# A change to a kernel

A Trainium2 kernel in raw Bass. Each change is traced through the code before it is run; then its result is given, and at the end why.

## The inputs

From the reference program:

~~~python
kernel_name = 'mk_adaln_d4_jaxref_r8_23a7aa'
~~~

The reference program's inputs, by name, type and shape:

~~~text
L0_attn_x: float32 [16, 256, 128]
L0_attn_wqkv: float32 [3072, 128]
L0_attn_wo: float32 [128, 1024]
L0_attn_q_norm_w: float32 [64]
L0_attn_k_norm_w: float32 [64]
L0_ffn_Wg: float32 [8, 128]
L0_ffn_W1: float32 [8, 256, 128]
L0_ffn_b1: float32 [8, 256]
L0_ffn_W2: float32 [8, 256, 128]
L0_ffn_b2: float32 [8, 256]
L0_ffn_W3: float32 [8, 128, 256]
L0_ffn_b3: float32 [8, 128]
L0_c: float32 [16, 128]
L0_wmod: float32 [128, 768]
L1_attn_emb_weight: float32 [32, 16]
L1_attn_qkv_w: float32 [3072, 128]
L1_attn_o_w: float32 [128, 1024]
L1_ffn_Wq: float32 [128, 128]
L1_ffn_bq: float32 [128]
L1_ffn_Wk: float32 [128, 128]
L1_ffn_bk: float32 [128]
L1_ffn_Wv: float32 [128, 128]
L1_ffn_bv: float32 [128]
L1_ffn_Wo: float32 [128, 128]
L1_ffn_bo: float32 [128]
L1_ffn_gW: float32 [128, 8]
L1_ffn_gb: float32 [8]
L1_ffn_W1: float32 [8, 128, 256]
L1_ffn_b1: float32 [8, 256]
L1_ffn_W2: float32 [8, 256, 128]
L1_ffn_b2: float32 [8, 128]
L1_ffn_ln1_g: float32 [128]
L1_ffn_ln1_b: float32 [128]
L1_ffn_ln2_g: float32 [128]
L1_ffn_ln2_b: float32 [128]
L1_c: float32 [16, 128]
L1_wmod: float32 [128, 768]
L2_attn_qw: float16 [128, 128]
L2_attn_kw: float16 [128, 128]
L2_attn_vw: float16 [128, 128]
L2_attn_ow: float16 [128, 128]
L2_ffn_gate_w: float32 [16, 128]
L2_ffn_gate_b: float32 [16]
L2_ffn_We1: float32 [16, 128, 64]
L2_ffn_be1: float32 [16, 64]
L2_ffn_We2: float32 [16, 64, 128]
L2_ffn_be2: float32 [16, 128]
L2_ffn_We3: float32 [16, 128, 64]
L2_ffn_be3: float32 [16, 64]
L2_ffn_ws1: float32 [128, 128]
L2_ffn_bs1: float32 [128]
L2_ffn_ws2: float32 [128, 128]
L2_ffn_bs2: float32 [128]
L2_ffn_ws3: float32 [128, 128]
L2_ffn_bs3: float32 [128]
L2_c: float32 [16, 128]
L2_wmod: float32 [128, 768]
L3_attn_W_qkv: float32 [128, 384]
L3_attn_b_qkv: float32 [384]
L3_attn_W_out: float32 [128, 128]
L3_attn_b_out: float32 [128]
L3_ffn_W_r: float32 [128, 128]
L3_ffn_W_k: float32 [128, 128]
L3_ffn_W_v: float32 [128, 128]
L3_ffn_mu_r: float32 [128]
L3_ffn_mu_k: float32 [128]
L3_c: float32 [16, 128]
L3_wmod: float32 [128, 768]
~~~

## The kernel

This version passes the check below. Parts that the changes do not touch are left out, as marked.

~~~python
import numpy as np
import concourse.bass as bass
from concourse import mybir
from contextlib import ExitStack
from itertools import cycle
from dataclasses import dataclass
from typing import Callable
F32 = mybir.dt.float32
F16 = mybir.dt.float16
BF16 = mybir.dt.bfloat16
ALU = mybir.AluOpType
ACT = mybir.ActivationFunctionType
# ... lines 13 to 16 left out
        self.sem, self.n = sem, 0
# ... lines 18 to 20 left out
class Bank:
    def __init__(self, t, full, free):
        self.t, self.full, self.free, self.n = t, full, free, 0
    def use(self):
        self.n += 1
        return Use(self.t, self.full, self.free, self.n)
class Use:
    def __init__(self, t, full, free, n):
        self.t, self.full, self.free, self.n, self.before = t, full, free, n, n - 1
@dataclass
class Stage:
    tensor: Callable
    vector: Callable
    scalar: Callable
    gpsimd: Callable
    sync: Callable
@dataclass
class Guest:
    steps: int
    take: Callable
    tensor: Callable
    vector: Callable
    scalar: Callable
    gpsimd: Callable
    sync: Callable
# ... lines 46 to 51 stand in the diff
    return None
def program(nc, dr, out, stages=STAGES):
    ctx = ExitStack()
    with ctx:
        sem = lambda n: ctx.enter_context(nc.semaphore(n))
        NB = 48960
        big = ctx.enter_context(nc.sbuf_tensor("big", [128, NB], F32))
        PALL = ctx.enter_context(nc.psum_tensor("pb", [128, 4096], F32))
        banks = [PALL[:, 512 * i:512 * i + 512] for i in range(8)]
        BK = [Bank(banks[i], sem(f"full{i}"), sem(f"free{i}")) for i in range(8)]
# ... lines 62 to 69 left out
        X = alloc(32 * 128).rearrange("p (t c) -> p t c", c=128)
        IDF = alloc(128)
# ... lines 72 to 78 left out
        WF = alloc(6400)
        WM = alloc(768)
        CT = alloc(16)
        MODS = [alloc(4 * 16).rearrange("p (k b) -> p k b", k=4) for _ in range(2)]
        GA = alloc(16 * 256).rearrange("p (b k) -> p b k", b=16)
# ... lines 84 to 86 left out
        XN = alloc(4 * 128).rearrange("p (k c) -> p k c", k=4)
# ... lines 88 to 109 left out
        st_gates, ld_ga, ld_gf = sem("st_gates"), sem("ld_ga"), sem("ld_gf")
# ... lines 111 to 114 left out
        mean_made = sem("mean_made")
        rstd_made = sem("rstd_made")
        normed_made = sem("normed_made")
# ... lines 118 to 128 left out
        def residual_gpsimd(e, n, tile):
            e.tensor_tensor(X[:, tile, :], X[:, tile, :], TMP[n % 2], ALU.add).then_inc(added, 1)
        def stats_vector(e, own, srcs, k0, signal):
            for i, a in enumerate(srcs):
                e.bn_stats(st[:, k0 + i, :], a).then_inc(own.sem, own.up())
            e.wait_ge(own.sem, own.n)
            for i in range(len(srcs)):
                t = e.bn_aggr(mv[:, k0 + i, :], st[:, k0 + i, :])
            if signal:
                t.then_inc(signal, 1)
        def rstd_gpsimd(e, own, n, k0, signal):
            e.tensor_scalar(rs[:, k0:k0 + n], mv[:, k0:k0 + n, 1], 1e-5, None, ALU.add).then_inc(own.sem, own.up())
            e.wait_ge(own.sem, own.n)
            e.tensor_tensor(rs[:, k0:k0 + n], rs[:, k0:k0 + n], EPS[:, 0:n], ALU.pow).then_inc(signal, 1)
        def by_places(c):
            return [8 * (c % 4) + 2 * i + c // 4 for i in range(4)]
        chunks = [0]
        norms = []
        class Norm:
            def __init__(self, own_v, own_g, mod, which, slots, r0, two_slots=False, tiles=None, same_order=False):
                self.ready = (lambda c: 4 * c + 4) if same_order else (lambda c: max(self.tiles(c)) + 1)
                self.tiles = tiles or (lambda c: range(4 * c, 4 * c + 4))
                self.ov, self.og, self.mod, self.which, self.slots, self.r0 = own_v, own_g, mod, which, slots, r0
                self.c0 = chunks[0]
# ... lines 153 to 156 left out
            def slot(self, c):
                return 4 * (c % 2) if self.two else 0
            def stats(self, e, c, i0=0, i1=4):
                if self.c0 == 0:
                    e.wait_ge(ld_x[c], 16)
                elif i0 == 0:
                    e.wait_ge(added, self.r0 - 32 + self.ready(c))
                stats_vector(e, self.ov, [X[:, self.tiles(c)[i], :] for i in range(i0, i1)], self.slot(c) + i0, mean_made if i1 == 4 else None)
# ... lines 165 to 172 stand in the diff
                        e.wait_ge(s.full, s.n)
                k0 = self.slot(c)
                for i in range(i0, i1):
                    t = e.tensor_scalar(XN[:, i, :], X[:, self.tiles(c)[i], :], mv[:, k0 + i, 0:1], rs[:, k0 + i:k0 + i + 1],
# ... lines 177 to 182 stand in the diff
                if s.before:
                    e.wait_ge(s.free, s.before)
                for i in range(4):
                    t = e.transpose(s.t[:, 128 * i:128 * i + 128], XN[:, i, :], IDF)
                t.then_inc(s.full, 1)
            def modulated(self, e, c, dst):
                s = self.slots["ln", c]
                e.wait_ge(s.full, s.n)
                for i in range(2):
                    b = 2 * c + i
                    src = s.t[:, 256 * i:256 * i + 256]
                    d = dst(i)
                    if len(d.shape) == 3:
# ... lines 196 to 211 stand in the diff
        def start_up():
            def sync(e):
                e.dma_start(CT, dr["c0"]).then_inc(ld_wm, 16)
                e.dma_start(WM, dr["wmod0"]).then_inc(ld_wm, 16)
                for k in range(8):
                    e.dma_start(X[:, 4 * k:4 * k + 4, :], dr["x"][:, 4 * k:4 * k + 4, :]).then_inc(ld_x[k], 16)
                    if k == 0:
                        e.dma_start(IDF, dr["ident"]).then_inc(ld_small, 16)
                        e.dma_start(WA[:, 0:2048], dr["wa0"][:, 0:2048]).then_inc(ld_wq, 16)
                        e.dma_start(wrow, dr["qkn"].partition_broadcast(128)).then_inc(ld_rope, 16)
# ... lines 222 to 228 left out
            def vector(e):
                e.memset(EPS[:, 0:16], -0.5).then_inc(constants_made, 1)
# ... lines 231 to 233 left out
        class Modulation:
# ... lines 235 to 237 left out
            def tensor(self, e, ug, uc):
                e.wait_ge(ld_wm, 32 * (self.k + 1))
                e.wait_ge(silu_made, self.k + 1)
                if uc.before:
                    e.wait_ge(uc.free, uc.before)
                for j, col in enumerate((0, 1, 3, 4) + ((2,) if self.k == 3 else ())):
                    t = mm(e, uc.t[:, 16 * j:16 * j + 16], WM[:, 128 * col:128 * col + 128], self.sc, True, True)
                t.then_inc(uc.full, 1)
                if ug.before:
                    e.wait_ge(ug.free, ug.before)
                for j, col in enumerate((2, 5)):
                    t = mm(e, ug.t[0:16, 128 * j:128 * j + 128], self.sc, WM[:, 128 * col:128 * col + 128], True, True)
                t.then_inc(ug.full, 1)
# ... lines 251 to 253 left out
            def gate(self, e, dst, tmp, src, u):
                own = self.own
                e.tensor_scalar(tmp, src, 0.0, 2.0, ALU.is_ge, ALU.mult)
                e.tensor_scalar(dst, src, -1.0, 0.25, ALU.mult, ALU.max).then_inc(own.sem, own.up())
                e.wait_ge(own.sem, own.n)
                e.tensor_tensor(dst, src, dst, ALU.max).then_inc(u.free, 1)
                e.wait_ge(u.free, u.n)
                return e.scalar_tensor_tensor(out=dst, in0=tmp, scalar=-1.0, in1=dst, op0=ALU.add, op1=ALU.mult)
            def vector(self, e, ug, uc):
                self.vector_shifts(e, uc)
                self.vector_gates(e, ug)
            def vector_shifts(self, e, uc):
                mod = MODS[self.k % 2]
                e.wait_ge(uc.full, uc.n)
                for j in range(4):
                    t = e.tensor_scalar(mod[:, j, :], uc.t[:, 16 * j:16 * j + 16], float(j % 2), None, ALU.add)
                if self.k == 3:
                    self.gate(e, GT, EPS[:, 48:64], uc.t[:, 64:80], uc)
                else:
                    t.then_inc(uc.free, 1)
            def vector_gates(self, e, ug):
                e.wait_ge(ug.full, ug.n)
                self.gate(e, self.gr[0:16, :], self.tmp[0:16, :], ug.t[0:16, 0:256], ug).then_inc(gates_made, 1)
            def sync(self, e):
# ... lines 278 to 284 stand in the diff
            def __init__(self):
                self.m = Modulation(0, big[:, base:base + 16], TMPS, big[:, base + 16:base + 272])
                self.uc, self.ug, self.ut = (BK[i].use() for i in range(3))
            def tensor(self, e):
                self.m.tensor(e, self.ug, self.uc)
# ... lines 290 to 294 left out
            def vector_rest(self, e):
                self.m.vector_gates(e, self.ug)
                e.wait_ge(ld_small, 16)
                e.tensor_copy(IDB, IDF)
                e.tensor_copy(IDX[:, 0:64], IDF[:, 64:128])
                e.tensor_copy(IDX[:, 64:128], IDF[:, 0:64]).then_inc(constants_made, 1)
# ... lines 301 to 312 left out
        pair_scored, pair_maxed, pair_exped, pair_turned = (sem(f"pair_{n}") for n in ("scored", "maxed", "exped", "turned"))
# ... lines 314 to 317 left out
        def wide_attention(layer, opening=None):
            causal = layer == 0
            top[0] = base
            own_v, own_g = Own(sem(f"wide_v{layer}")), Own(sem(f"wide_g{layer}"))
# ... lines 322 to 336 left out
            if causal:
# ... lines 338 to 342 left out
                SS = [alloc(64) for _ in range(3)]
# ... lines 344 to 347 left out
            p0, r0, b0, c0 = 128 * wides[0], residuals[0], 16 * wides[0], 64 * wides[0]
            wides[0] += 1
            residuals[0] += 32
            ring = BK[5:8]
# ... lines 352 to 358 left out
            def take(*key, ring=ring):
                slots[key] = ring[taken[0] % len(ring)].use()
                taken[0] += 1
# ... lines 362 to 391 left out
            norm = Norm(own_v, own_g, MODS[layer % 2], 0, slots, r0)
# ... lines 393 to 399 left out
            def fill(e, s):
                if s.before:
                    e.wait_ge(s.free, s.before)
                return s.t
# ... lines 404 to 416 left out
            def tensor_project(e, a, u):
                if not 0 <= a < 16:
                    return
                if u == 0:
                    norm.wait_made(e, a // 2)
# ... lines 422 to 424 left out
                if causal:
                    qk, tile, half = block(u)
# ... lines 427 to 443 left out
            def tensor_sums(e, t):
                for step, c in posts(t):
                    if step == "turn":
                        s = slots[step, c]
                        e.wait_ge(recip_made, b0 + c + 1)
                        e.transpose(fill(e, s)[0:32, 0:128], RC, IDF).then_inc(s.full, 1)
            def tensor_extra(e, t, a, b, u):
                if 0 <= b < 16 and u in v_at:
                    tensor_v(e, b, v_at.index(u))
                for step, c in posts(t):
                    if step in ("c0", "c1"):
                        qt = int(step[1])
                        s = slots[step, c]
                        e.wait_ge(chunk_scaled, c0 + 4 * c + 4)
# ... lines 458 to 464 left out
            def tensor_v(e, b, n):
                tile, half = n // 2, n % 2
# ... lines 467 to 470 left out
            def scores(e, p):
# ... lines 472 to 479 left out
                bank = [banks[2 * (p % 2) + i] for i in range(2)]
# ... lines 481 to 487 left out
                for qt in range(2):
                    w = 128 if causal and qt == 0 else 256
                    at = 0 if qt == 0 else width - 256
# ... lines 491 to 495 left out
            def turn(e, p):
                e.wait_ge(pair_exped, p0 + p + 1)
                for i in range(2):
                    for blk in range(width // 128):
                        at = width // 128 * i + (blk if causal else 2 * (blk % 2) + blk // 2)
# ... lines 501 to 509 left out
            def value(e, p):
# ... lines 511 to 513 left out
                if p % 2 == 0 and c >= 1:
                    e.wait_ge(chunk_out, c0 + c)
# ... lines 516 to 530 left out
            def tensor(e):
                if causal:
# ... lines 533 to 541 left out
                    for bank, n in settled:
                        e.wait_ge(bank.free, n)
                else:
                    e.wait_ge(ld_bias, 32)
                    for i, s in enumerate(flips):
                        mm(e, fill(e, s)[:, :], FLIP, raw[:, 512 * i:512 * i + 512], True, True).then_inc(s.full, 1)
                    for bank, n in settled:
                        e.wait_ge(bank.free, n)
# ... lines 550 to 564 left out
            def vector_project(e, a, u):
# ... lines 566 to 568 left out
                if causal:
                    N = 8 * a + u
                    qk, tile, half = block(u)
# ... lines 572 to 585 left out
            def vector_squares(e, a, u):
# ... lines 587 to 592 left out
                e.tensor_reduce(SS[a % 3][:, 8 * u:8 * u + 8], h3(SQ[(8 * a + u) % 2]), AXX, ALU.add).then_inc(ssq_made, 1)
# ... lines 594 to 609 left out
            def vector_extra(e, t, a, b, u):
                for step, c in posts(t):
                    if step in ("c0", "c1"):
# ... lines 613 to 615 left out
                        if qt == 0:
                            e.wait_ge(ld_ga, 16 * (layer + 1))
# ... lines 618 to 626 left out
            def vector_v(e, b, n):
                tile, half = n // 2, n % 2
# ... lines 629 to 721 left out
            def scalar_v(e, b, n):
                tile, half = n // 2, n % 2
# ... lines 724 to 743 left out
            def scalar_turn(e, b, u):
                if causal and 0 <= b < 16:
                    qk, tile, half = block(u)
# ... lines 747 to 762 left out
            def exps(e, p):
# ... lines 764 to 769 left out
                for qt in range(2):
                    at = 0 if qt == 0 else width - 256
# ... lines 772 to 817 left out
            def gpsimd_rstd(e, b, qk):
                half = SS[b % 3][:, 32 * qk:32 * qk + 32]
# ... lines 820 to 823 left out
            def gpsimd_tick(e, t, a, b, u):
# ... lines 825 to 840 left out
                for step, c in posts(t):
                    if step in ("scale0", "scale1"):
                        half = int(step[5])
# ... lines 844 to 893 left out
            tail = Guest(4, lambda i: take_tick(128 + left[i], 16, 17, left[i], ring=BK[6:8]),
# ... lines 895 to 921 left out
        def keep_top2(e, own, src, n, E, tri, dst, w1, w2):
# ... lines 923 to 929 left out
            at = own.n
# ... lines 931 to 954 left out
        def moe(k, E, X1=None):
            pairs = k == 2
            own, own_g = Own(sem(f"moe_v{k}")), Own(sem(f"moe_g{k}"))
# ... lines 958 to 1007 left out
            c0 = moe_chunks[0]
# ... lines 1009 to 1015 left out
            def take(ring, *key):
                r = rings[ring]
                slots[key] = r[taken[ring] % len(r)].use()
                taken[ring] += 1
            if k == 0:
                pieces = ["stats", "normed", "turn", "logits", "gate", "spread", "seed"]
                at = {p: i + 1 for i, p in enumerate(pieces)}
            elif k == 1:
                pieces = ["x1", "logits", "gate", "spread", "seed"]
                at = dict(zip(pieces, (0, 1, 3, 6, 7)))
            else:
                pieces = ["stats", "normed", "turn", "logits", "gate", "groups", "top_a", "top_b"]
                at = dict(zip(pieces, (0, 1, 3, 4, 5, 6, 7, 8)))
# ... lines 1029 to 1037 left out
            def steps(t):
                c, u = t // nunit, t % nunit
                found = [(c + ahead, p) for p in pieces if at[p] == u and c + ahead < 8]
                if pairs and t >= 9 and u == 2 and c + ahead - 1 < 8:
                    found = [(c + ahead - 1, "spread")] + found
                return found
# ... lines 1044 to 1050 left out
            tiles = by_places if pairs else lambda c: range(4 * c, 4 * c + 4)
            norm = Norm(own, own_g, MODS[k % 2], 2, slots, r0, tiles=tiles) if X1 is None else None
            def fill(e, s):
                if s.before:
                    e.wait_ge(s.free, s.before)
                return s.t
# ... lines 1057 to 1148 left out
            def tensor(e):
                e.wait_ge(ld_wf, 16 * (k + 1))
                for t in range(T + 2):
                    if t < T:
                        tensor_up(e, t)
                    if t >= 2:
                        tensor_down(e, t - 2)
                    if t < T:
                        for c, p in steps(t):
                            tensor_piece(e, c, p)
                    if t == modulated_at:
                        modulation.tensor(e, slots["gates",], slots["shifts",])
                    if 0 <= tail_at(t) < tail.steps:
                        tail.tensor(e, tail_at(t))
                    if guest and 0 <= t - guests_at < guest.steps:
                        guest.tensor(e, t - guests_at)
# ... lines 1165 to 1495 left out
            own_end = Guest(3, nothing, lambda e, i: None, lambda e, i: vector_finish(e, 7, i + 1), lambda e, i: None,
                            lambda e, i: gpsimd_finish(e, 7, i + 1), own_sync) if k == 1 else None
            tail, guest = yield start, own_end
# ... lines 1499 to 1518 left out
            if guest:
# ... lines 1520 to 1523 left out
                def mem_free(e):
                    if pairs:
                        s = slots["v", 6 * nunit + 7, 0]
                        e.wait_ge(s.free, s.n)
                guest.mem_free = mem_free
            yield Stage(tensor, vector, scalar, gpsimd, sync)
        def fill(e, s):
            if s.before:
                e.wait_ge(s.free, s.before)
            return s.t
# ... lines 1534 to 1564 left out
        SLOT, ROW = 8 * 8 * 256, 8 * 256
# ... lines 1566 to 1573 left out
        class Parts:
# ... lines 1575 to 1591 left out
            def out(self, e, b):
# ... lines 1593 to 1595 left out
                for a in range(3):
                    e.wait_ge(part_made[a], m + 1)
                    for what in range(2):
                        for e2 in range(2):
# ... lines 1600 to 1602 left out
                            dst = bass.AP(dr["parts"].tensor, off, [[256, 64], [3 * SLOT if what == 0 else SLOT, ns], [1, 256]])
# ... lines 1604 to 1646 left out
        def narrow_attention(k):
            place(stack_top)
            own, own_g = Own(sem(f"narrow_v{k}")), Own(sem(f"narrow_g{k}"))
# ... lines 1650 to 1653 left out
            if k == 1:
# ... lines 1655 to 1659 left out
                bias_scaled, q_out = sem("bias_scaled"), sem("q_out")
# ... lines 1661 to 1683 left out
            ring = BK[5:8]
            taken = [0]
            slots = {}
            norm = Norm(own, own_g, MODS[k % 2], 2 if k == 1 else 0, slots, r0)
            last = 128 + 9
            guests_at = 126 if k == 1 else 98
            def steps(t):
                b, i = t // 8 + 2, t % 8
                c = (b + 2 - b % 2) // 2
                found = []
                if b < 16:
                    found += [(b, piece) for at, piece in ((3, "qk0"), (5, "qk1" if causal else "split"),
                                                           (7, "split" if causal else "none"), (7, "v")) if at == i]
                if c < 8:
                    found += [(c, piece) for at, piece in (((2, "normed0"), (4, "normed1"), (7, "turn")) if b % 2 else
                                                           ((2, "stats0"), (4, "stats1"))) if at == i]
                return [f for f in found if f[1] != "none"]
# ... lines 1701 to 1714 left out
            def take(*key, ring=ring):
                slots[key] = ring[taken[0] % len(ring)].use()
                taken[0] += 1
# ... lines 1718 to 1724 left out
            def tensor_piece(e, b, p):
                if p == "turn":
                    norm.turn(e, b)
                elif p in ("qk0", "qk1"):
                    if p == "qk0":
                        norm.wait_made(e, b // 2)
                    s = slots[p, b]
                    bk = fill(e, s)
                    one, two = ((Wq, Wk) if k == 1 else (Wq, Wqs) if p == "qk0" else (Wk, Wks))
                    mm(e, bk[:, 0:256], one, h_of(b), True, True)
                    mm(e, bk[:, 256:512], two, h_of(b), True, True).then_inc(s.full, 1)
                elif p == "v":
                    s = slots[p, b]
                    bk = fill(e, s)
                    h = h_of(b)
                    mm(e, bk[:, 0:128], h[:, 0:128], Wv, True, True)
                    mm(e, bk[:, 128:256], h[:, 128:256], Wv, True, True).then_inc(s.full, 1)
# ... lines 1742 to 1813 left out
            def tensor(e):
                for bank, n in settled:
                    e.wait_ge(bank.free, n)
# ... lines 1817 to 1880 left out
            def vector_piece(e, b, p):
# ... lines 1882 to 1886 left out
                elif p == "qk0" and not causal:
                    s = slots[p, b]
                    bk = empty(e, s)
                    e.wait_ge(q_out, b + 1)
                    e.tensor_scalar(QK[:, 256:512], bk[:, 256:512], bk_, None, ALU.add).then_inc(s.free, 1)
# ... lines 1892 to 1920 left out
            def vector_post(e, step, b):
# ... lines 1922 to 1927 left out
                elif step == "c":
                    s = slots[step, b]
                    bk = empty(e, s)
                    for qt in range(2):
                        n = 2 * b + qt
                        y = bk[:, 128 * qt:128 * qt + 128]
                        if causal:
                            if n == 0:
                                e.wait_ge(ld_ga, 16 * (k + 1))
# ... lines 1937 to 1954 left out
            def vector_hosted(e, i):
                if i == 0:
                    if k == 1:
                        e.wait_ge(ld_wi, 16)
                        e.tensor_scalar(bqs, bq, 8.0 ** -0.5, None, ALU.mult).then_inc(bias_scaled, 1)
# ... lines 1960 to 1967 left out
            def vector(e):
                pads_vector(e, False)
                for t in range(last + 1):
                    if t < 128:
                        rowmax(e, t)
                    if t:
                        for step, b in posts(t - 1):
                            vector_post(e, step, b)
                        for b, piece in steps(t - 1):
                            vector_piece(e, b, piece)
                        if tail_at(t - 1) >= 0:
                            tail.vector(e, tail_at(t - 1))
                        if 0 <= t - 1 - guests_at < guest.steps:
                            guest.vector(e, t - 1 - guests_at)
            def scalar_piece(e, b, p):
                if p == "turn":
                    c = b
                    if c >= 3:
                        s = slots["c", 2 * (c - 3) + 1]
                        e.wait_ge(s.full, s.n)
                    elif c == 0:
                        start.ht_free(e)
                    norm.modulated(e, c, lambda n: HTn[c % 3][:, 256 * n:256 * n + 256])
                elif p == "qk0" and not causal:
                    s = slots[p, b]
                    bk = empty(e, s)
                    if b >= 2:
                        e.wait_ge(part3, parts.b0 + b - 1)
                    act(e, QKB[b % 2][:, 0:256], bk[:, 0:256], ACT.Identity, bqs, 8.0 ** -0.5).then_inc(q_out, 1)
            def scalar_hosted(e, i):
                for b, piece in hosted_step(i):
                    if b == 0 and piece == "qk0" and k == 1:
                        start.mem_free(e)
                        e.wait_ge(bias_scaled, 1)
# ... lines 2002 to 2060 left out
            def gpsimd_post(e, step, b):
                for qt in range(2):
# ... lines 2063 to 2070 left out
                    elif step == "d" and not causal:
                        zb = Z[qt]
                        e.wait_ge(z_normed, n + 1)
                        e.tensor_tensor(zb, zb, LNW[:, 0:128], ALU.mult).then_inc(own_g.sem, own_g.up())
                        e.wait_ge(own_g.sem, own_g.n)
                        e.tensor_tensor(X1a[:, n, :], zb, LNW[:, 128:256], ALU.add).then_inc(x1_made, 1)
# ... lines 2077 to 2121 left out
            own_end = Guest(4, lambda i: [take(step, b, ring=BK[6:8]) for step, b in own_tail(i) if step not in "zd"],
                            tail_do(tensor_post), tail_do(vector_post), tail_do(scalar_post), tail_do(gpsimd_post), nothing)
            tail, guest = yield start, own_end
# ... lines 2125 to 2128 left out
            guest.mem_free = lambda e: e.wait_ge(scored_t, p0 + 112)
            settled = [(b, b.n) for b in BK[0:5]] if k == 2 else []
            for t in range(last):
                for h in neg(t):
                    take("neg", h)
                for step, b in posts(t):
                    if step not in "zd":
                        take(step, b)
                for b, piece in steps(t):
                    take_piece(b, piece)
                if tail_at(t) >= 0:
                    tail.take(tail_at(t))
                if 0 <= t - guests_at < guest.steps:
                    guest.take(t - guests_at)
            yield Stage(tensor, vector, scalar, gpsimd, sync)
        def layer3_attention():
            place(20480)
            own, own_g = Own(sem("layer3_v")), Own(sem("layer3_g"))
            bi = WI[:, 512:643]
            HTF = WA.rearrange("p (i b t) -> p i b t", i=32, b=16)
# ... lines 2149 to 2155 stand in the diff
            def wait_qk(e, g):
                s = slots["qk", g]
                e.wait_ge(s.free, s.n)
            parts = Parts(own_g, p0, 4, wait_qk)
            ring = [BK[6], BK[7], BK[5]]
            taken = [0]
            slots = {}
            norm = Norm(own, own_g, MODS[1], 0, slots, residuals[0], two_slots=True, tiles=by_places, same_order=True)
            def steps(t):
                found = [] if t < 0 else [(t // 4 + ahead, p) for at, p, ahead in ((0, "qk", 3), (1, "split", 3), (2, "v", 2))
                         if at == t % 4 and t // 4 + ahead < 16]
                found += [(4 + (t - first) // 4, p) for first, p in ((2, "stats"), (3, "normed"), (5, "ln"))
                          if t >= first and (t - first) % 4 == 0 and (t - first) // 4 < 4]
                return found
# ... lines 2170 to 2178 left out
            def take(*key, ring=ring):
                slots[key] = ring[taken[0] % len(ring)].use()
                taken[0] += 1
            def y_at(t):
                return [(t - 42) // 6] if t >= 42 and (t - 42) % 6 == 0 and (t - 42) // 6 < 4 else []
            def tensor_piece(e, g, p):
                if p == "ln":
                    norm.turn(e, g)
                if p not in ("qk", "v"):
                    return
                if p == "qk" and g in (0, 8):
                    norm.wait_made(e, 3 if g == 0 else 7)
                s = slots[p, g]
                bk = fill(e, s)
                if p == "qk":
                    h = HTF[:, 2 * g:2 * g + 2, :, :].rearrange("p i b t -> p (i b t)")
                    mm(e, bk[:, 0:256], Wq, h, True, True)
                    mm(e, bk[:, 256:512], Wk, h, True, True).then_inc(s.full, 1)
                else:
                    for i in range(2):
                        t = mm(e, bk[:, 128 * i:128 * i + 128], HTF[:, 2 * g + i, :, :].rearrange("p b t -> p (b t)"), Wv, True, True)
                    t.then_inc(s.full, 1)
# ... lines 2201 to 2235 left out
            def value(e, u):
                g, it, half = u // 4, u // 2, u % 2
# ... lines 2238 to 2259 left out
            def tensor_y(e, c):
                s, v = slots["y", c], slots["c", 16 * (c // 4) + 15]
                e.wait_ge(v.free, v.n)
                bk = fill(e, s)
                for i, ti in enumerate(by_places(c)):
                    x = e.transpose(bk[:, 128 * i:128 * i + 128], YT[:, ti // 2, 128 * (ti % 2):128 * (ti % 2) + 128], IDF)
                x.then_inc(s.full, 1)
            def tensor(e):
                for bank, n in settled:
                    e.wait_ge(bank.free, n)
                for t in range(last):
# ... lines 2271 to 2283 left out
                    for step, it in posts(t):
# ... lines 2285 to 2291 left out
                        elif step == "a":
                            v = slots["back", it]
                            e.wait_ge(v.free, v.n)
                            e.transpose(fill(e, s)[:, 0:128], OSN[it % 2], IDF).then_inc(s.full, 1)
                        else:
                            a = slots["a", it]
                            e.wait_ge(a.free, a.n)
                            mm(e, fill(e, s)[:, 0:128], Wo, OTB[it % 2][:, 0:128], True, True).then_inc(s.full, 1)
# ... lines 2300 to 2305 left out
            def rowmax(e, u):
                it, half = u // 2, u % 2
# ... lines 2308 to 2313 left out
            def vector_piece(e, g, p):
# ... lines 2315 to 2322 left out
                if p == "qk":
                    e.wait_ge(q_out, g + 1)
                    e.tensor_scalar(QKB[g % 2][:, 256:512], bk[:, 256:512], bi[:, 1:2], None, ALU.add).then_inc(s.free, 1)
# ... lines 2326 to 2332 left out
            def vector_post(e, step, it):
# ... lines 2334 to 2339 left out
                elif step == "c":
                    s = slots[step, it]
                    bk = empty(e, s)
                    e.scalar_tensor_tensor(out=YT[:, :, 8 * it:8 * it + 8],
                                           in0=bk[:, 0:128].rearrange("p (b t) -> p b t", b=16), scalar=bi[:, 2:3],
                                           in1=GT.unsqueeze(2).to_broadcast([128, 16, 8]),
                                           op0=ALU.add, op1=ALU.mult).then_inc(s.free, 1)
            def vector_hosted(e, i):
                if i == 0:
                    e.wait_ge(ld_wi, 48)
                    e.tensor_scalar(bqs, bi[:, 0:1], 8.0 ** -0.5, None, ALU.mult).then_inc(bias_scaled, 1)
# ... lines 2351 to 2361 stand in the diff
                    for step, it in posts(t - 1):
                        vector_post(e, step, it)
                    for g, p in steps(t - 1):
                        if p in ("qk", "v"):
                            vector_piece(e, g, p)
                    for c in y_at(t - 1):
                        vector_y(e, c)
# ... lines 2369 to 2379 left out
            def scalar_piece(e, g, p):
                if p == "ln":
                    turned_back(e, g)
                if p != "qk":
                    return
                s = slots[p, g]
                bk = empty(e, s)
                if g >= 2:
                    e.wait_ge(part3, parts.b0 + g - 1)
                act(e, QKB[g % 2][:, 0:256], bk[:, 0:256], ACT.Identity, bqs, 8.0 ** -0.5).then_inc(q_out, 1)
            def scalar_hosted(e, i):
                for g, p in hosted_step(i):
                    if g == 0 and p == "qk":
                        start.mem_free(e)
                        e.wait_ge(bias_scaled, 1)
# ... lines 2395 to 2457 left out
                parts.out(e, 2)
            def sync(e):
                for g in range(3, 16):
                    parts.out(e, g)
# ... lines 2462 to 2479 stand in the diff
                e.wait_ge(o_out, o0 + 32)
# ... lines 2481 to 2487 stand in the diff
                for it in neg(t):
                    take("neg", it)
                for step, it in posts(t):
                    take(step, it)
                for g, p in steps(t):
                    if p in ("qk", "v", "ln"):
                        take(p, g)
                for c in y_at(t):
                    take("y", c)
                if 0 <= t - guests_at < guest.steps:
                    guest.take(t - guests_at)
            yield Stage(tensor, vector, scalar, gpsimd, sync)
        def layer3_mix():
            own, own_g = Own(sem("mix_v")), Own(sem("mix_g"))
            WR, WK, WV = (WF[:, 128 * i:128 * i + 128] for i in range(3))
            mu, om = WF[:, 384:386], WF[:, 386:388]
            WR1, WR0, WK1, WK0 = (WF[:, 512 + 128 * i:640 + 128 * i] for i in range(4))
            HP = [WF[:, 1024 + 516 * i:1540 + 516 * i].rearrange("p (i t) -> p i t", i=4) for i in range(4)]
            KA = [WF[:, 3088 + 512 * i:3600 + 512 * i] for i in range(2)]
            RR = [WF[:, 4112 + 512 * i:4624 + 512 * i] for i in range(2)]
            v4 = lambda a: a.rearrange("p (i c) -> p i c", i=4)
# ... lines 2509 to 2514 stand in the diff
            def places_of(a, c):
# ... lines 2516 to 2529 stand in the diff
                s = slots[p, c]
                if p == "val":
                    if c < 4:
                        e.wait_ge(gated_weights, c + 1)
                    e.wait_ge(squared, c + 1)
                    bk = fill(e, s)
                    for i in range(4):
                        x = mm(e, bk[:, 128 * i:128 * i + 128], KA[c % 2][:, 128 * i:128 * i + 128], GWV[:, 4 * (c % 4) + i, :], True, True)
                    x.then_inc(s.full, 1)
                    return
                if c == 0 and p == "key":
                    e.wait_ge(folded, 4)
                norm.wait_made(e, c)
                bk, h = fill(e, s), HP[c % 4]
# ... lines 2544 to 2555 left out
            def vector_stats(e, c):
                start.x_ready(e, c)
                norm.stats(e, c)
            def vector_add(e, c):
                s, g, r, xs = slots["val", c], slots["gate", c], RR[c % 2], places_of(X, c)
                e.wait_ge(g.free, g.n)
                bk = empty(e, s)
                e.tensor_tensor(r, r, bk[:, :], ALU.mult).then_inc(s.free, 1)
                e.wait_ge(s.free, s.n)
# ... lines 2565 to 2571 stand in the diff
                    if c >= 2:
                        v = slots["val", c - 2]
                        e.wait_ge(v.full, v.n)
                    act(e, KA[c % 2], bk[:, :], ACT.Relu).then_inc(s.free, 1)
                    e.wait_ge(s.free, s.n)
                    act(e, KA[c % 2], KA[c % 2], ACT.Square).then_inc(squared, 1)
                elif p == "gate":
                    s = slots["gate", c]
# ... lines 2580 to 2583 left out
                    if c < 4:
                        act(e, HP[c][:, :, 0:1], HP[c][:, :, 128:129], ACT.Copy).then_inc(opened, 1)
            def store(e, c):
                e.wait_ge(mixed, c + 1)
                e.dma_start(places_of(out, c), places_of(X, c)).then_inc(st_out, 16)
            def tensor_hosted(e, i):
                for c, p in hosted_step(i):
# ... lines 2591 to 2597 stand in the diff
                    e.wait_ge(ld_wf, 64)
                    e.tensor_scalar(om, mu, -1.0, 1.0, ALU.mult, ALU.add).then_inc(shares_made, 1)
                    for h in HP:
                        x = e.memset(h[:, :, 0:1], 0.0)
                    x.then_inc(padded, 1)
                for c, p in hosted_step(i):
                    if p == "stats":
                        vector_stats(e, c)
                    elif p == "normed":
                        norm.normed(e, c)
# ... lines 2608 to 2610 left out
            def gpsimd_hosted(e, i):
                for c, p in hosted_step(i):
                    if p == "rstd":
                        norm.rstd(e, c)
                if i == 2:
                    e.wait_ge(shares_made, 1)
                    for j, W, one, rest in ((0, WR, WR1, WR0), (1, WK, WK1, WK0)):
                        e.tensor_scalar(one, W, mu[:, j:j + 1], None, ALU.mult).then_inc(folded, 1)
# ... lines 2619 to 2659 stand in the diff
                    store(e, c)
                e.wait_ge(st_out, 128)
            ring = cycle(BK[0:5])
# ... lines 2663 to 2675 stand in the diff
            e.dma_start(WA[:, 0:4096], dr["wa1"]).then_inc(ld_wa, 16)
            e.dma_start(WI, dr["wi"]).then_inc(ld_wi, 16)
            e.dma_start(CT, dr["c1"]).then_inc(ld_wm, 16)
            e.dma_start(WM, dr["wmod1"]).then_inc(ld_wm, 16)
# ... lines 2680 to 2685 left out
        ends = [next(part) for part in parts]
# ... lines 2687 to 2749 left out
    S = sin[:, ch].T * np.where(c8 % 2 == 0, -1.0, 1.0)[:, None]
# ... lines 2751 to 2804 left out
def kernel(**inputs):
# ... lines 2806 to 2810 left out
    feed, dr = {}, {}
    for n, a in arrays.items():
        feed[f"in_{n}"] = np.ascontiguousarray(a)
        dr[n] = nc.dram_tensor(f"in_{n}", a.shape, mybir.dt.from_np(a.dtype), kind="ExternalInput").ap()
    dr["parts"] = nc.dram_tensor("parts", (4, 2, 128, 8, 256), BF16, kind="Internal").ap()
    dr["comb"] = nc.dram_tensor("comb", (3, 16, 512), F32, kind="Internal").ap()
    dr["gates"] = nc.dram_tensor("gates", (16, 256), F32, kind="Internal").ap()
    dr["recip"] = nc.dram_tensor("recip", (2, 32, 128), F32, kind="Internal").ap()
    dr["scratch"] = nc.dram_tensor("scratch", (16, 512), F32, kind="Internal").ap()
# ... lines 2820 to 2823 left out
~~~

## The check

Each version is built for the chip and then run in the instruction-level simulator with its race detector on. The run must end, and the outputs must be finite and agree with the reference within bounds. A version can fail by a data race, a semaphore race, a deadlock, NaN or inf, wrong values, a read of memory that it has not written, or a refusal by the build. The simulator fills memory that was never written with NaN and refuses most reads of bytes that still belong to an earlier tile.

## Change 1, to the kernel above

~~~diff
--- before.py
+++ after.py
@@ -46,6 +46,7 @@
     ht_free: Callable = None
     mem_free: Callable = None
     x_ready: Callable = None
+    half_ready: Callable = None
     bank: Callable = None
     vector_first: Callable = None
 def nothing(e):
@@ -165,8 +166,8 @@
             def rstd(self, e, c):
                 e.wait_ge(mean_made, self.c0 + c + 1)
                 rstd_gpsimd(e, self.og, 4, self.slot(c), rstd_made)
-            def normed(self, e, c, i0=0, i1=4):
-                if i0 == 0:
+            def normed(self, e, c, i0=0, i1=4, half=None):
+                if i0 == 0 and not half:
                     e.wait_ge(rstd_made, self.c0 + c + 1)
                     if c or self.last:
                         s = self.slots["ln", c - 1] if c else self.last.slots["ln", 7]
@@ -177,6 +178,8 @@
                                         ALU.subtract, ALU.mult)
                 if i1 == 4:
                     t.then_inc(normed_made, 1)
+                elif half:
+                    t.then_inc(half, 1)
             def turn(self, e, c):
                 s = self.slots["ln", c]
                 e.wait_ge(normed_made, self.c0 + c + 1)
@@ -196,16 +199,18 @@
                         src = src.rearrange("p (i t) -> p i t", i=d.shape[1])
                     t = act(e, d, src, ACT.Identity, self.mod[:, self.which, b:b + 1], self.mod[:, self.which + 1, b:b + 1])
                 t.then_inc(s.free, 1)
-            def modulated_tiles(self, e, c, dst):
+            def modulated_tiles(self, e, c, dst, i0=0, i1=4):
                 s = self.slots["ln", c]
-                e.wait_ge(s.full, s.n)
-                for i, tile in enumerate(self.tiles(c)):
+                if i1 == 4:
+                    e.wait_ge(s.full, s.n)
+                for i, tile in list(enumerate(self.tiles(c)))[i0:i1]:
                     b, d = tile // 2, dst(i)
                     src = s.t[:, 128 * i:128 * i + 128]
                     if len(d.shape) == 3:
                         src = src.rearrange("p (i t) -> p i t", i=d.shape[1])
                     t = act(e, d, src, ACT.Identity, self.mod[:, self.which, b:b + 1], self.mod[:, self.which + 1, b:b + 1])
-                t.then_inc(s.free, 1)
+                if i1 == 4:
+                    t.then_inc(s.free, 1)
             def wait_made(self, e, c):
                 s = self.slots["ln", c]
                 e.wait_ge(s.free, s.n)
@@ -278,7 +283,8 @@
                 e.wait_ge(gates_made, self.k + 1)
                 e.dma_start(dr["gates"], self.gr[0:16, :]).then_inc(st_gates, 16)
                 e.wait_ge(st_gates, 16 * (self.k + 1))
-                e.dma_start(GA[:, :, 0:128], dr["gates"][:, 0:128].partition_broadcast(128)).then_inc(ld_ga, 16)
+                of = slice(128, 256) if self.k == 3 else slice(0, 128)
+                e.dma_start(GA[:, :, 0:128], dr["gates"][:, of].partition_broadcast(128)).then_inc(ld_ga, 16)
         def second_gates(e, k):
             e.dma_start(GA[:, :, 128:256], dr["gates"][:, 128:256].partition_broadcast(128)).then_inc(ld_gf, 16)
         class Opening:
@@ -2149,7 +2155,7 @@
             YT = X1A.rearrange("p (b t) -> p b t", b=16)
             OV = [alloc(512) for _ in range(2)]
             bqs = bqs1
-            bias_scaled, q_out = sem("bias_scaled3"), sem("q_out3")
+            bias_scaled, q_out, half_added = sem("bias_scaled3"), sem("q_out3"), sem("half_added")
             Wq, Wk, Wv, Wo = (WI[:, 128 * i:128 * i + 128] for i in range(4))
             p0, h0, v0, o0 = pairs_n[0], negs_n[0], valued_n[0], outs_n[0]
             lag, last, guests_at = 4, 64 + 9, 42
@@ -2351,11 +2357,12 @@
                     ones_vector(e)
                 for g, p in hosted_step(i):
                     vector_piece(e, g, p)
-            def vector_y(e, c):
+            def vector_y(e, c, i0=0, i1=4):
                 s = slots["y", c]
                 bk = empty(e, s)
-                xs = X[:, 8 * (c % 4):8 * (c % 4) + 8, :].rearrange("p (i h) c -> p i h c", h=2)[:, :, c // 4, :]
-                e.tensor_tensor(xs, xs, bk[:, :].rearrange("p (i c) -> p i c", i=4), ALU.add).then_inc(s.free, 1)
+                xs = X[:, 8 * (c % 4):8 * (c % 4) + 8, :].rearrange("p (i h) c -> p i h c", h=2)[:, i0:i1, c // 4, :]
+                t = e.tensor_tensor(xs, xs, bk[:, :].rearrange("p (i c) -> p i c", i=4)[:, i0:i1, :], ALU.add)
+                t.then_inc(s.free if i1 == 4 else half_added, 1)
             def vector(e):
                 pads_vector(e, True)
                 for t in range(last):
@@ -2462,18 +2469,19 @@
                     parts.back(e, g - 1)
                     if g == 6:
                         e.wait_ge(gated, 96)
-                        second_gates(e, 3)
                         e.dma_start(WF[:, 0:dr["wf3"].shape[1]], dr["wf3"]).then_inc(ld_wf, 16)
                 parts.back(e, 15)
                 guest.sync(e)
             start = Guest(15, lambda i: [take(p, g, ring=BK[6:8]) for g, p in hosted_step(i) if p in ("qk", "v", "ln")],
                           tensor_hosted, vector_hosted, scalar_hosted, gpsimd_hosted, sync_hosted)
-            own_end = Guest(4, lambda i: take("y", 4 + i, ring=BK[5:8]), lambda e, i: tensor_y(e, 4 + i), lambda e, i: vector_y(e, 4 + i),
-                            lambda e, i: None, lambda e, i: None, nothing)
+            own_end = Guest(4, lambda i: take("y", 4 + i), lambda e, i: tensor_y(e, 4 + i),
+                            lambda e, i, *half: vector_y(e, 4 + i, *half), lambda e, i: None, lambda e, i: None, nothing)
             _, guest = yield start, own_end
             def x_ready(e, c):
                 s = slots["y", c]
                 e.wait_ge(s.free, s.n)
+            def half_ready(e):
+                e.wait_ge(half_added, 1)
             def mem_free(e):
                 e.wait_ge(maxed, p0 + 64)
                 e.wait_ge(exped, p0 + 64)
@@ -2481,7 +2489,7 @@
             def bank():
                 taken[0] += 1
                 return ring[(taken[0] - 1) % 3].use()
-            guest.x_ready, guest.mem_free, guest.bank = x_ready, mem_free, bank
+            guest.x_ready, guest.half_ready, guest.mem_free, guest.bank = x_ready, half_ready, mem_free, bank
             settled = [(b, b.n) for b in BK[0:4]]
             taken[0] = 0
             for t in range(last):
@@ -2509,6 +2517,7 @@
             GWV = WA[:, 0:2048].rearrange("p (b c) -> p b c", b=16)
             squared, opened, padded, shares_made, folded = (sem(n) for n in ("squared", "opened", "padded", "shares_made", "folded"))
             gated_weights, mixed = sem("gated_weights"), sem("mixed")
+            half_mean, half_rstd, half_normed, half_turned = (sem(f"half_{n}") for n in ("mean", "rstd", "normed", "turned"))
             r0 = residuals[0]
             slots = {}
             norm = Norm(own, own_g, MODS[1], 2, slots, r0, two_slots=True, tiles=by_places, same_order=True)
@@ -2516,14 +2525,28 @@
                 return a[:, 8 * (c % 4):8 * (c % 4) + 8, :].rearrange("p (i h) c -> p i h c", h=2)[:, :, c // 4, :]
             def hosted_step(i):
                 pieces = (("stats", 0), ("rstd", 1), ("normed", 2), ("ln", 4), ("key", 6), ("gate", 8), ("val", 10))
-                return [(c, p) for c in range(4) for p, at in pieces if 6 * c + at == i]
-            def steps(t):
-                return [(4 + t - late, p) for late, p in ((1, "ln"), (2, "val"), (-1, "y"), (1, "key"), (1, "gate")) if 0 <= t - late < 4]
+                return [(c, p) for c in range(4) for p, at in pieces if 6 * c + at + (c == 3 and p == "val") == i]
+            steps = [(4, "y"), (5, "y"), (4, "ln"), (4, "key"), (5, "ln"), (6, "y"), (4, "gate"), (4, "val"), (7, "y")]
+            for c in range(5, 8):
+                steps += [(c, "key")] + [(c + 1, "ln")] * (c < 7) + [(c, "gate"), (c, "val")]
             def take(c, p, bank):
                 if p in ("ln", "key", "gate", "val"):
                     slots[p, c] = bank()
+            def tensor_first(e):
+                s = slots["ln", 4]
+                bk = fill(e, s)
+                e.wait_ge(half_normed, 1)
+                for i in range(4):
+                    if i == 2:
+                        e.wait_ge(normed_made, norm.c0 + 5)
+                    t = e.transpose(bk[:, 128 * i:128 * i + 128], XN[:, i, :], IDF)
+                    if i == 1:
+                        t.then_inc(half_turned, 1)
+                t.then_inc(s.full, 1)
             def tensor_piece(e, c, p):
-                if p == "ln":
+                if p == "ln" and c == 4:
+                    tensor_first(e)
+                elif p == "ln":
                     norm.turn(e, c)
                 if p not in ("key", "gate", "val"):
                     return
@@ -2565,7 +2588,10 @@
                 e.tensor_tensor(xs, xs, v4(r), ALU.add).then_inc(mixed, 1)
             def scalar_piece(e, c, p):
                 if p == "ln":
-                    norm.modulated_tiles(e, c, lambda i: HP[c % 4][:, i, 1:129])
+                    if c == 4:
+                        e.wait_ge(half_turned, 1)
+                        norm.modulated_tiles(e, c, lambda i: HP[c % 4][:, i, 1:129], 0, 2)
+                    norm.modulated_tiles(e, c, lambda i: HP[c % 4][:, i, 1:129], 2 * (c == 4))
                 elif p == "key":
                     s = slots["key", c]
                     bk = empty(e, s)
@@ -2591,7 +2617,7 @@
                     tensor_piece(e, c, p)
             def vector_hosted_first(e, i):
                 for c, p in hosted_step(i):
-                    if p == "val":
+                    if p == "val" and c < 3:
                         vector_add(e, c)
             def vector_hosted(e, i):
                 if i == 0:
@@ -2619,41 +2645,56 @@
                         e.tensor_scalar(rest, W, om[:, j:j + 1], None, ALU.mult).then_inc(folded, 1)
                 if 3 <= i < 7:
                     q = slice(4 * (i - 3), 4 * (i - 3) + 4)
-                    e.wait_ge(ld_gf, 64)
-                    e.tensor_tensor(GWV[:, q, :], WV.unsqueeze(1).to_broadcast([128, 4, 128]), GA[:, q, 128:256],
+                    e.wait_ge(ld_ga, 64)
+                    e.tensor_tensor(GWV[:, q, :], WV.unsqueeze(1).to_broadcast([128, 4, 128]), GA[:, q, 0:128],
                                     ALU.mult).then_inc(gated_weights, 1)
             def sync_hosted(e):
                 for c in range(4):
                     store(e, c)
             def tensor(e):
-                tail.tensor(e, 0)
-                start.mem_free(e)
-                for t in range(6):
-                    for c, p in steps(t):
-                        if p == "y":
-                            tail.tensor(e, c - 4)
-                        else:
-                            tensor_piece(e, c, p)
+                for n, (c, p) in enumerate(steps):
+                    if n == 2:
+                        start.mem_free(e)
+                    if p == "y":
+                        tail.tensor(e, c - 4)
+                    else:
+                        tensor_piece(e, c, p)
             def vector(e):
-                tail.vector(e, 0)
-                vector_stats(e, 4)
-                for t in range(6):
-                    if t == 0:
-                        tail.vector(e, 1)
-                    if t < 4:
-                        norm.normed(e, 4 + t)
-                    if t >= 2:
-                        vector_add(e, 2 + t)
-                    if 0 < t < 3:
-                        tail.vector(e, t + 1)
-                    if t < 3:
-                        vector_stats(e, 5 + t)
+                k0 = norm.slot(4)
+                tail.vector(e, 0, 0, 2)
+                start.half_ready(e)
+                stats_vector(e, own, [X[:, i, :] for i in by_places(4)[:2]], k0, half_mean)
+                tail.vector(e, 0, 2, 4)
+                start.x_ready(e, 4)
+                norm.stats(e, 4, 2, 4)
+                tail.vector(e, 1)
+                e.wait_ge(half_rstd, 1)
+                s = slots["ln", 3]
+                e.wait_ge(s.full, s.n)
+                norm.normed(e, 4, 0, 2, half_normed)
+                e.wait_ge(rstd_made, norm.c0 + 5)
+                norm.normed(e, 4, 2, 4)
+                vector_stats(e, 5)
+                vector_add(e, 3)
+                norm.normed(e, 5)
+                tail.vector(e, 2)
+                vector_stats(e, 6)
+                tail.vector(e, 3)
+                norm.normed(e, 6)
+                vector_stats(e, 7)
+                vector_add(e, 4)
+                norm.normed(e, 7)
+                for c in range(5, 8):
+                    vector_add(e, c)
             def scalar(e):
-                for t in range(6):
-                    for c, p in steps(t):
-                        scalar_piece(e, c, p)
+                for c, p in steps:
+                    scalar_piece(e, c, p)
             def gpsimd(e):
-                for c in range(4, 8):
+                e.wait_ge(half_mean, 1)
+                rstd_gpsimd(e, own_g, 2, norm.slot(4), half_rstd)
+                e.wait_ge(mean_made, norm.c0 + 5)
+                rstd_gpsimd(e, own_g, 2, norm.slot(4) + 2, rstd_made)
+                for c in range(5, 8):
                     norm.rstd(e, c)
             def sync(e):
                 for c in range(4, 8):
@@ -2663,13 +2704,11 @@
             start = Guest(30, lambda i: [take(c, p, start.bank) for c, p in hosted_step(i)],
                           tensor_hosted, vector_hosted, scalar_hosted, gpsimd_hosted, sync_hosted, vector_first=vector_hosted_first)
             tail, _ = yield start, None
-            tail.take(0)
-            for t in range(6):
-                for c, p in steps(t):
-                    if p == "y":
-                        tail.take(c - 4)
-                    else:
-                        take(c, p, lambda: next(ring).use())
+            for c, p in steps:
+                if p == "y":
+                    tail.take(c - 4)
+                else:
+                    take(c, p, lambda: next(ring).use())
             yield Stage(tensor, vector, scalar, gpsimd, sync)
         def next_weights(e):
             e.wait_ge(st_table, 16)
~~~

### Trace

1. The hunks, in order.
 - Stage/Guest fields: `half_ready` is added, default None.
 - `Norm.normed`: a `half` semaphore skips the opening waits and takes the increment when `i1 != 4`.
 - `modulated_tiles`: takes a range; `s.full` wait and `s.free` increment happen only when `i1 == 4`.
 - Gates: for k=3, `GA[:, :, 0:128]` receives DRAM gate columns 128:256; `second_gates(e, 3)` is dropped.
 - `vector_y`: takes a range; its first half signals `half_added`.
 - `own_end`: takes "y" from the default ring [BK6, BK7, BK5].
 - Mix: four half semaphores, the flat `steps` list, `tensor_first`, val of chunk 3 hosted at i=29 with its add moved into the mix, and new vector, scalar and gpsimd orders.

2. Gates. Is the mix's gate fully loaded, under the right name? `ld_ga` gains 16 per k, so `e.wait_ge(ld_ga, 64)` means all four loads. The last brings columns 128:256 into `GA[:, q, 0:128]`, which the GWV product reads. Layer 3's first gate travels through GT, used by step "c". The shown user of `ld_gf` at 64 is rewritten in the same hunk. The write is at the place and time of the old one, behind `st_gates` at 64.

3. `vector_y` on chunk 4. `tail.vector(e, 0, 0, 2)` waits for the y bank through `empty`, adds tiles 0 and 1, and increments `half_added` to 1. `start.half_ready(e)` waits for 1, then `stats_vector` reads `by_places(4)[:2]` = tiles 1 and 3. The slice with h = c//4 = 1, i = 0:2 is also tiles 1 and 3. The second call adds tiles 5 and 7 and signals `s.free`, and `x_ready(e, 4)` waits for that. The two indices agree and both reads are fenced.

4. Statistics counts. Is any count off by one? First half: `half_mean` 1, then gpsimd makes `rs[0:2]` and signals `half_rstd` 1. Second half: `norm.stats(e, 4, 2, 4)` has i1 == 4, so `mean_made` reaches c0+5; gpsimd waits for that, makes `rs[2:4]` and signals `rstd_made`, which vector awaits at c0+5. Slot 4*(4 % 2) = 0 was last used by chunk 2, whose `normed` is covered by vector's wait for `slots["ln", 2]` full in chunk 3's `normed`: PE's chunk 2 transposes waited for `normed_made`. Chunks 5 to 7 follow with one increment each.

5. XN. `norm.normed(e, 4, 0, 2, half_normed)` skips its waits, but the caller waits `half_rstd` and `slots["ln", 3]` full first, so chunk 3's transposes have finished reading XN. Tiles 2 and 3 are written while PE may read tiles 0 and 1: disjoint columns of SBUF. `normed(e, 5)` waits ln 4 full through its own lines. No overwrite here.

6. Deadlock through the moved add. val 3 is taken at i=29, t=42+29=71, the last hosted take. At t=72 a further "posts" take could shift the ring, but the `posts` lines are left out; the vector loop `for t in range(last)` handles posts only to t-1 = 71, so no evacuated post lies there. Then y4, y5, y6 follow val 3, and y6 reuses val 3's bank. PE meets y6 after ln 5; vector runs `vector_add(e, 3)` before `normed(e, 5)`, so val 3 is freed first. y7 reuses y4's bank, freed long before.

7. The other waits of `steps`. PE ln 5 needs normed 5, which needs ln 4 full (earlier on PE). ln 6 needs normed 6, which follows vector's y7; PE's y7 precedes ln 6. ln 7 follows key 6 and needs normed 7, which follows `vector_add(e, 4)`, which needs val 4, earlier on PE. No cycle is found.

8. HP[0] for chunk 4: scalar may now write tiles 0 and 1 after `half_turned`. PE's key 0 and gate 0 matmuls precede those transposes, and the Trainium skill's TensorE page has matmuls complete in program order. Scalar's own copy of column 128 for chunk 0 is earlier on its queue, and before this write scalar waits on its own later increments, `s.free` after the Relu of keys 1 to 3. That write is covered.

9. The ln 4 bank. `tensor_first` fills one bank from BK[0:5]: tiles 0 and 1 go to columns 0:256, and
 `if i == 1: t.then_inc(half_turned, 1)`.
 PE then waits `normed_made` at c0+5 and writes columns 256:384 and 384:512 of the same `bk`, incrementing `s.full`. One 512-column fp32 slice is exactly 2 KiB, so both halves lie in one bank, and each transpose covers all 128 partitions, so all four quadrants.

10. Scalar's side: `e.wait_ge(half_turned, 1)`, then `modulated_tiles(..., 0, 2)` with i1 = 2. The `if i1 == 4` guard skips `s.full`, so two activations read `s.t[:, 0:128]` and `s.t[:, 128:256]`. Does anything hold PE's transposes 2 and 3 until those reads end? PE's only wait between is `normed_made`, raised by vector's `normed(e, 4, 2, 4)`. That vector path waits `rstd_made` from gpsimd and nothing from scalar. In the other direction scalar waits for nothing after `half_turned`.

11. Is the shared bank harmless because the columns are disjoint? The Trainium skill's PSUM page says a TensorE write and a ScalarE read in one bank × quadrant collide even at disjoint columns, and tells authors to guard by bank rather than address. The kernel itself keeps that discipline elsewhere: in the "qk" piece vector waits `q_out` before reading columns 256:512 of the bank scalar reads at 0:256, though no data flows between them. The new code has no equivalent. In time, vector's second normed is two tensor_scalars directly after the first half, and rstd for it was started well earlier, so PE's later transposes can come while scalar's two activations run.

12. Remaining: scalar's second call with i0 = 2 waits `s.full`, so tiles 2 and 3 are read after being written, and `s.free` rises once. `half_turned`, `half_normed`, `half_mean`, `half_rstd` and `half_added` each get one increment and a wait at 1, so no wait can be met by a wrong increment. The vector halves of the y bank face no PE write.

13. Weighing: values, counts and queue order appear consistent, so wrong values or a hang look unlikely. The one open fault is PE writing the upper half of the ln 4 bank with no order against ScalarE reading its lower half. The forecast is a PSUM bank conflict reported as a race, with a small chance that the checker accepts it.

Verdict before the run: it fails with a data race (chance of passing: 16 in 100).

### Result

The version failed with a data race.

~~~text
PsumBankConflict: PSUM bank conflict (core 0): Activation READ(pb) and the earlier PE WRITE(pb) both use PSUM bank 0, partitions 0-31, and nothing orders them: the earlier instruction is PE instruction #18266 and engine Activation is only synchronized with PE instructions through #18264.
Prior Instruction I-25211 :  PE Matmult out=[dt.float32@pb_set+384:[[4096, 128], [1, 128]]] in=[dt.float32@big_set+4096:[[48960, 128], [1, 128]], dt.float32@big_set+21280:[[48960, 128], [1, 128]]] start_tensor_calc=True stop_tensor_calc=True is_transpose=True tile_size=(128, 128) tile_position=(0, 0)  update:S[full0]++1
Current Instruction I-43103 : ACT Activation wait:S[half_turned]>=1 out=[dt.float32@big_set+10433:[[48960, 128], [1, 128]]] in=[dt.float32@pb_set:[[4096, 128], [1, 128]], dt.float32@big_set+16688:[[48960, 128], [1, 1]], dt.float32@big_set+16704:[[48960, 128], [1, 1]], 0] func=ActivationFunctionType.Identity 
~~~

## Trying a fix

Steps 10 and 11 found it. The write is PE #18266, the `pb_set+384` transpose raising `full0`; Activation, reading `pb_set` after `half_turned`, is synchronized only through #18264, the second transpose. PE needs a count from the last half read before its third transpose.

~~~diff
--- before.py
+++ after.py
@@ -212,4 +212,5 @@
                 if i1 == 4:
                     t.then_inc(s.free, 1)
+                return t
             def wait_made(self, e, c):
                 s = self.slots["ln", c]
@@ -2540,4 +2541,5 @@
                     if i == 2:
                         e.wait_ge(normed_made, norm.c0 + 5)
+                        e.wait_ge(half_turned, 2)
                     t = e.transpose(bk[:, 128 * i:128 * i + 128], XN[:, i, :], IDF)
                     if i == 1:
@@ -2591,5 +2593,5 @@
                     if c == 4:
                         e.wait_ge(half_turned, 1)
-                        norm.modulated_tiles(e, c, lambda i: HP[c % 4][:, i, 1:129], 0, 2)
+                        norm.modulated_tiles(e, c, lambda i: HP[c % 4][:, i, 1:129], 0, 2).then_inc(half_turned, 1)
                     norm.modulated_tiles(e, c, lambda i: HP[c % 4][:, i, 1:129], 2 * (c == 4))
                 elif p == "key":
~~~

PE raises `half_turned` to 1, the second ScalarE read raises it to 2, and PE's third transpose waits for 2. ScalarE's increment follows its own wait for 1, so the shared count does not race. ScalarE needs only the first two transposes, so no cycle arises, and no semaphore is added. The later half remains ordered by `s.full`. The remaining risk is a second fault hidden in the reordered mix, especially in left-out lines. Chance of passing: 86 in 100.

The patched version passed the check.

The run confirms that PE's wait for `half_turned` at 2 orders its later transposes after ScalarE's two early reads; the patched version was not run on a chip. The patch cures the fault. It gives up any overlap of those reads with the last two transposes. A second slot for one half, taken from the ring that starts at `BK[0]`, might allow the overlap, but it would shift the banks of the later slots. The other hunks were not tested alone.

## Why change 1 failed

The deciding rule is on the PSUM page of the Trainium skill: accesses by two engines to one bank and quadrant must be ordered, whatever the columns.

Before the change, `turn` made all four transposes under one `s.full`. `modulated_tiles` always waited for `s.full` before its first read, and the next user of the bank waited for `s.free`.

On a chip. The harm comes whenever the accesses overlap in time: the PSUM page reports `PSUM_COLLISION` and mostly wrong data for the colliding reader. The overlap on a chip was not run.

The trace in hindsight. The forecast of a data race was right, and steps 9 to 11 decided it. Step 10 is false where it says "scalar waits for nothing after `half_turned`", but the second `modulated_tiles` call has i1 = 4 and waits `s.full`, as step 12 itself states. The two early reads come before that wait, so the finding stands. Step 3 also says that the first call "adds tiles 0 and 1"; those are positions 0 and 1 of the chunk, and the tiles of `X` are 1 and 3, as its next sentences have it.

Step 11's timing is an estimate, and the message does not need it. Step 6 rests partly on left-out `posts` lines, and step 8 on left-out matmul lines. The patched version keeps the gate load, the flat `steps` and the vector order, and it passed, so the doubts of steps 2 to 7 are settled for the simulator.

To carry over. When a hand-over between any two of TensorE, VectorE and ScalarE is split so that the reader starts on half a PSUM bank, check that the writer's remaining stores to that bank are ordered against the early reads, or that the halves lie in different banks or different 32-partition quadrants; disjoint columns are not enough.
